# A change to a kernel

A Trainium2 kernel in raw Bass. Each change is traced through the code before it is run; then its result is given, and at the end why.

## The inputs

From the reference program:

~~~python
kernel_name = 'mk_recurrent_d2_jaxref_r8_6437e5'
~~~

The reference program's inputs, by name, type and shape:

~~~text
L0_attn_hidden_states: float32 [4, 1024, 256]
L0_attn_Wq: float32 [256, 256]
L0_attn_bq: float32 [256]
L0_attn_Wk: float32 [128, 256]
L0_attn_bk: float32 [128]
L0_attn_Wv: float32 [128, 256]
L0_attn_bv: float32 [128]
L0_attn_Wo: float32 [256, 256]
L0_attn_bo: float32 [256]
L0_attn_rand_matrix: float32 [8, 16]
L0_ffn_wg: float32 [8, 256]
L0_ffn_w1: float32 [8, 256, 352]
L0_ffn_w2: float32 [8, 176, 256]
L1_attn_Wq: float32 [256, 256]
L1_attn_bq: float32 [256]
L1_attn_Wk: float32 [256, 256]
L1_attn_bk: float32 [256]
L1_attn_Wv: float32 [256, 256]
L1_attn_bv: float32 [256]
L1_attn_Wo: float32 [256, 256]
L1_attn_bo: float32 [256]
L1_ffn_gate_w: float32 [16, 256]
L1_ffn_expert_gate_up: float32 [16, 352, 256]
L1_ffn_expert_down: float32 [16, 256, 176]
L1_ffn_shared_gate_up: float32 [1408, 256]
L1_ffn_shared_down: float32 [256, 704]
L1_ffn_shared_gate_vec: float32 [1, 256]
~~~

## The kernel

This version passes the check below. Parts that the changes do not touch are left out, as marked.

~~~python
from contextlib import ExitStack, contextmanager
import concourse.bass as bass
# ... lines 3 to 9 stand in the diff
P = 128
BATCH, SEQ, HID = 4, 1024, 256
TOKENS = BATCH * SEQ
TILES = TOKENS // P
KT = HID // P
CHUNK = 512
CHUNKS = TOKENS // CHUNK
TPC = CHUNK // P
HEADS, D = 16, 16
KV_HEADS = 8
# ... lines 20 to 22 left out
POS_TILES = SEQ // P
EPS = 1e-5
NEG = -1e30
# ... lines 26 to 33 left out
HALF = MID // 2
WU = 2 * MID
# ... lines 36 to 40 left out
GH = 4
GROUPS = HEADS // GH
STRIP, VW = 32, D + 1
QK_TILES = 2 * HID // P
STACK = P - 2
APART = 4
ROUNDS = GROUPS * BATCH
SPAN = SEQ // CHUNK
@contextmanager
def phase(nc, shared=None):
    if shared is not None:
        yield shared
        return
    with ExitStack() as ctx:
        ctx.callback(nc.all_engine_barrier)
        with nc.Block() as block:
            yield ctx, block
# ... lines 58 to 61 left out
class Steps:
    def __init__(self, eng, sem):
        self.eng, self.sem, self.n, self.base = eng, sem, 0, 0
    def link(self, ins):
        self.n += 1
        ins.then_inc(self.sem, 1)
        self.eng.wait_ge(self.sem, self.base + self.n)
def three_passes(pe, out, w_hi, w_lo, x_hi, x_lo, kt, first=True, last=True, check=False):
    n = 0
    for k in range(kt):
        for w, x in ((w_hi, x_hi), (w_hi, x_lo), (w_lo, x_hi)):
            ins = pe.matmul(out, w(k), x(k), start=first and n == 0, stop=last and n == 3 * kt - 1,
                            skip_group_check=check)
            n += 1
    return ins
# ... lines 77 to 84 left out
def split_weights(nc, tag, pairs, loads, scale=(), shared=None):
    with phase(nc, shared) as (ctx, block):
# ... lines 87 to 90 left out
        @block.sync
        def _(sp):
            for dst, src in loads:
                sp.dma_start(dst, src).then_inc(w_in, 16)
        @block.vector
        def _(dve):
            dve.wait_ge(w_in, 16 * len(loads))
            for dst, src, factor in scale:
                dve.tensor_scalar(dst, src, factor, None, ALU.mult).then_inc(scaled, 1)
# ... lines 100 to 133 left out
    for shape in shapes:
# ... lines 135 to 142 left out
class Routing:
    def __init__(self, nc, ctx, tag, logits, E, TOP, guard, NT, owned, tile_ids, pos, wts, te):
        T = TILES
        def sb(name, shape, dt=F32):
            return ctx.enter_context(nc.sbuf_tensor(f"{tag}_{name}", shape, dt))
# ... lines 148 to 153 left out
        self.logits, self.tile_ids, self.pos, self.wts, self.te = logits, tile_ids, pos, wts, te
# ... lines 155 to 158 left out
        self.need, self.whole, self.more, self.ends, self.base = (sb(x, [P, E]) for x in ("need", "whole", "more", "ends", "base"))
# ... lines 160 to 172 left out
    def sum_prefixes(self, pe, bank, before, every):
        pe.wait_ge(self.cum_done, 1)
        pe.matmul(bank[:, 0:self.E], before, self.cum[:, TILES - 1, :], start=True, stop=True)
        pe.matmul(bank[:, self.E:2 * self.E], every, self.cum[:, TILES - 1, :], start=True, stop=True).then_inc(self.prefix_done, 1)
    def pieces(self, dve, bank):
        T, E, TOP = TILES, self.E, self.TOP
        r = Steps(dve, self.steps)
        logits, left, used, cum, same, rank, wts = self.logits, self.left, self.used, self.cum, self.same, self.rank, self.wts
        top, one, total, need, whole, more, ends, base = (self.top, self.one, self.total, self.need, self.whole, self.more, self.ends,
                                                          self.base)
        def over(x):
            return x.unsqueeze(2).broadcast_to([P, T, E])
        def soften(part):
            if part == 0:
                r.link(dve.tensor_reduce(top[:, :], logits[:, :, 0:E], AX.X, ALU.max))
            if part == 1:
                dve.tensor_tensor(left[:, :, :], logits[:, :, 0:E], over(top[:, :]), ALU.subtract).then_inc(self.shifted, 1)
            if part == 2:
                dve.wait_ge(self.soft_done, 1)
                r.link(dve.tensor_reduce(total[:, :], left[:, :, :], AX.X, ALU.add))
                r.link(dve.reciprocal(total[:, :], total[:, :]))
            if part == 3:
                r.link(dve.tensor_tensor(left[:, :, :], left[:, :, :], over(total[:, :]), ALU.mult))
                dve.wait_ge(self.rank_done, E)
        def choose(k, part):
            sk = same[k][:, :, :]
            r3 = rank[:, :].unsqueeze(1).broadcast_to([P, T, E])
            if part == 0:
                r.link(dve.tensor_reduce(wts[:, :, k], left[:, :, :], AX.X, ALU.max))
            if part == 1:
                r.link(dve.tensor_tensor(sk, left[:, :, :], over(wts[:, :, k]), ALU.is_equal))
            if part == 2:
                r.link(dve.tensor_tensor(sk, sk, r3, ALU.mult))
            if part == 3:
                r.link(dve.tensor_reduce(one[:, :], sk, AX.X, ALU.max))
            if part == 4:
                r.link(dve.tensor_tensor(sk, over(one[:, :]), r3, ALU.is_equal))
            if part == 5 and k:
                r.link(dve.tensor_tensor(used[:, :, :], same[0][:, :, :] if k == 1 else used[:, :, :], sk, ALU.add))
            if part == 6 and k < TOP - 1:
                r.link(dve.scalar_tensor_tensor(left[:, :, :], sk, -4.0, left[:, :, :], ALU.mult, ALU.add))
        def add_up(part):
            if part == 0:
                r.link(dve.tensor_copy(cum[:, :, :], used[:, :, :]))
            else:
                d = 1 << part - 1
                pairs = cum[:, :, :].rearrange("p (a b) e -> p a b e", b=2 * d)
                r.link(dve.tensor_tensor(pairs[:, :, d:2 * d, :], pairs[:, :, d:2 * d, :],
                                         pairs[:, :, d - 1:d, :].broadcast_to([P, T // (2 * d), d, E]), ALU.add))
                if 2 * d == T:
                    dve.sem_inc(self.cum_done, 1)
        def place(part):
            if part == 0:
                r.link(dve.tensor_reduce(total[:, :], wts[:, :, :], AX.X, ALU.add))
                if self.guard:
                    r.link(dve.tensor_scalar(total[:, :], total[:, :], self.guard, None, ALU.add))
                r.link(dve.reciprocal(total[:, :], total[:, :]))
                r.link(dve.tensor_tensor(wts[:, :, :], wts[:, :, :], total[:, :].unsqueeze(2).broadcast_to([P, T, TOP]), ALU.mult))
            if part == 1:
                dve.wait_ge(self.prefix_done, 1)
                r.link(dve.tensor_copy(self.prefix[:, :], bank[:, 0:2 * E]))
                dve.sem_inc(self.prefix_out, 1)
                r.link(dve.tensor_scalar(need[:, :], self.prefix[:, E:2 * E], 1.0 / P, None, ALU.mult))
                r.link(dve.tensor_scalar(whole[:, :], need[:, :], ROUND, ROUND, ALU.add, ALU.subtract))
            if part == 2:
                r.link(dve.tensor_tensor(more[:, :], need[:, :], whole[:, :], ALU.is_gt))
                r.link(dve.tensor_tensor(need[:, :], whole[:, :], more[:, :], ALU.add))
                r.link(dve.tensor_scalar(need[:, :], need[:, :], 1.0, None, ALU.max))
                r.link(dve.tensor_copy(ends[:, :], need[:, :]))
            if part == 3:
                d = 1
                while d < E:
                    pairs = ends[:, :].rearrange("p (a b) -> p a b", b=2 * d)
                    r.link(dve.tensor_tensor(pairs[:, :, d:2 * d], pairs[:, :, d:2 * d],
                                             pairs[:, :, d - 1:d].broadcast_to([P, E // (2 * d), d]), ALU.add))
                    d *= 2
            if part == 4:
                r.link(dve.tensor_tensor(base[:, :], ends[:, :], need[:, :], ALU.subtract))
                r.link(dve.scalar_tensor_tensor(base[:, :], base[:, :], float(P), self.prefix[:, 0:E], ALU.mult, ALU.add))
            if part == 5:
                r.link(dve.tensor_tensor(cum[:, :, :], cum[:, :, :], used[:, :, :], ALU.subtract))
            if part == 6:
                r.link(dve.tensor_tensor(cum[:, :, :], cum[:, :, :], base[:, :].unsqueeze(1).broadcast_to([P, T, E]), ALU.add))
            k, half = divmod(part - 7, 2)
            if part >= 7 and half == 0:
                r.link(dve.tensor_tensor(same[k][:, :, :], same[k][:, :, :], cum[:, :, :], ALU.mult))
            if part >= 7 and half == 1:
                r.link(dve.tensor_reduce(self.pos_f[:, :, k], same[k][:, :, :], AX.X, ALU.add))
                if k == TOP - 1:
                    dve.tensor_copy(self.pos[:, :, :], self.pos_f[:, :, :]).then_inc(self.slots_done, 1)
        def owners(part):
            first, last = self.NT * part // self.OWNED, self.NT * (part + 1) // self.OWNED
            n = last - first
            mine = self.owner[:, 0:n * E].rearrange("p (n e) -> p n e", e=E)
            r.link(dve.tensor_tensor(mine, self.tile_ids[:, first:last].unsqueeze(2).broadcast_to([1, n, E]),
                                     ends[0:1, :].unsqueeze(1).broadcast_to([1, n, E]), ALU.is_ge))
# ... lines 269 to 284 left out
def scatter(pool, routing, rows, xs_dram, sent, m):
# ... lines 286 to 290 left out
    pool.indirect_dma_start(xs_dram, bass.IndirectOffsetOnAxis(routing.pos[:, t, k:k + 1], 0), rows[:, t, :], None).then_inc(sent[i], 16)
def first_attention(nc, a, x_v, x_sb, rows, mean_rstd, xs_dram, logits, w_raw, w_all, bias, cos, sin, rblk, ident,
                    before, every, tile_ids, o_dram, pos, wts, te, sent):
    NQ, NQK, NV = HEADS * D, QK_HEADS * D, KV_HEADS * D
    BATCHED, GROUP, PAIR = 4, 4, 2
    BESIDE, RING = 3 * POS_TILES, 18
    QUADS, PAIRS = TILES // GROUP, TILES // PAIR
    with phase(nc) as (ctx, block):
        def sem(name):
            return new_semaphore(nc, ctx, f"fa_{name}")
        def sb(name, shape, dt=F32):
            return ctx.enter_context(nc.sbuf_tensor(f"fa_{name}", shape, dt))
# ... lines 303 to 345 left out
        def _(sp):
            def fill(g):
                sp.dma_start(x_sb[:, GROUP * g:GROUP * (g + 1), :],
                             x_v[GROUP * g:GROUP * (g + 1)].rearrange("t p n -> p t n")).then_inc(x_in[g], 16)
            def empty(layer, t):
                wide = EMPTY[layer]
                sp.dma_start(xs_dram[layer].rearrange("(p t) n -> p t n", p=P)[:, bass.ds(t * wide, wide), :],
                             blank[:, :].unsqueeze(1).broadcast_to([P, wide, HID])).then_inc(emptied[layer], 16)
# ... lines 354 to 366 left out
            sp.dma_start(before, a["before"]).then_inc(sums_in, 16)
            sp.dma_start(every, a["every"]).then_inc(sums_in, 16)
            sp.dma_start(tile_ids, a["tile_ids"].rearrange("(a n) -> a n", a=1)[:, 0:SLOTS1]).then_inc(ids_in, 16)
# ... lines 370 to 376 left out
        def _(dve):
            route = routing.pieces(dve, psT[0])
            def statistics(g):
# ... lines 380 to 384 left out
                dve.tensor_scalar(some, some, EPS, None, ALU.add).then_inc(eps_done, 1)
# ... lines 386 to 436 left out
            def sine_sums(t, i, b):
# ... lines 438 to 440 left out
                dve.tensor_reduce(A[:, i % 2, :, :], apart[:, i % 2, :, :, :], AX.X, ALU.add).then_inc(A_done, 1)
# ... lines 442 to 479 left out
        def _(act):
# ... lines 481 to 543 left out
            act.dma_start(ident[:], a["ident"]).then_inc(ident_in, 16)
# ... lines 545 to 554 left out
        def _(pool):
            def rotate(t, i, b):
# ... lines 557 to 568 left out
                pool.tensor_tensor(rot[:, i % 2, :], rot_a[:, i % 2, :], rot_b[:, i % 2, :], ALU.add).then_inc(rot_done, 1)
# ... lines 570 to 583 left out
        def _(pe):
# ... lines 585 to 588 left out
            def transpose(q):
# ... lines 590 to 592 left out
                for t in range(PAIR * q, PAIR * (q + 1)):
                    for k in range(KT):
                        at = (t - PAIR * q) * HID + k * P
                        ins = pe.transpose(psT[q % 2][:, at:at + P], rows[:, t, k * P:(k + 1) * P], ident[:])
                ins.then_inc(xT_done, 1)
            def project(t, i, b):
# ... lines 599 to 610 left out
                ins = pe.matmul(psV[:, 0:NV], ones[:], b_two[:, NQK:NQK + NV], start=False, stop=True, skip_group_check=True)
                if t < PAIRS:
                    for j, s in enumerate(range(PAIR * t, PAIR * (t + 1))):
                        ins = three_passes(pe, psV[:, NV + j * E0:NV + (j + 1) * E0], lambda k: x_hi(s, k), lambda k: x_lo(s, k),
                                           lambda k: w_all[0][:, k, NQK + NV:], lambda k: w_all[1][:, k, NQK + NV:], KT, check=True)
                ins.then_inc(v_done, 1)
            def transpose_rotated(t, i, b):
# ... lines 618 to 620 left out
                for k in range(NQK // P):
                    ins = pe.transpose(psR[:, k * P:(k + 1) * P], rot[:, i % 2, k * P:(k + 1) * P], ident[:])
                ins.then_inc(rotT_done, 1)
            def random_projection(t, i, b):
# ... lines 625 to 627 left out
                for k in range(NQK // P):
                    ins = pe.matmul(psP[:, k * 64:(k + 1) * 64], rotT[:, i % 2, k * P:(k + 1) * P], rblk[:],
                                    start=k == 0, stop=True, skip_group_check=True)
                ins.then_inc(p_done, 1)
            def sum_groups(t, i, b):
# ... lines 633 to 635 left out
                for g in range(KV_HEADS):
                    ins = pe.matmul(psO[i % 2][:, 0:NQ], ident[:], weighed[:, i % 2, g, :], start=g == 0, stop=g == KV_HEADS - 1)
                ins.then_inc(sums_done, 1)
# ... lines 639 to 654 left out
class Buffers:
    RAW, SB, XR, YR = 2, 4, 4, 4
# ... lines 657 to 675 left out
        self.X, = spans(arena, (2, KT, CHUNK))
# ... lines 677 to 680 left out
def project_beside_experts(nc, tag, o_tile, scale, s_keep, s_dram, w_dram, E, NT, te, w_hi, w_lo, xs_dram, ys_dram, ident, bufs,
                           load_first=None, load_last=None):
    XR, YR, RAW, OB, SB = bufs.XR, bufs.YR, bufs.RAW, bufs.OB, bufs.SB
    LAG, PAIR = 2, TILES // E
# ... lines 685 to 687 left out
    with phase(nc) as (ctx, block):
        def sem(name):
            return new_semaphore(nc, ctx, f"{tag}_{name}")
        def sb(name, shape, dt=F32):
            return ctx.enter_context(nc.sbuf_tensor(f"{tag}_{name}", shape, dt))
# ... lines 693 to 751 left out
        def _(pe):
            owners = {}
            def load_owner(t, i, b):
                _, values = nc.values_load_multi_w_load_instructions(te[0:1, t:t + 1], (pe.engine,), min_val=0, max_val=E - 1,
# ... lines 756 to 762 left out
            def transpose_o(t):
# ... lines 764 to 766 left out
                for k in range(KT):
                    ins = pe.transpose(psT[at % 2][:, k * P:(k + 1) * P], o_st[:, t % OB, k * P:(k + 1) * P], ident[:])
                ins.then_inc(oT_done, 1)
            def project(t):
# ... lines 771 to 773 left out
                for k in range(KT):
                    ins = pe.matmul(psY[at % 2][:, 0:HID], oT[:, t % PAIR, k * P:(k + 1) * P], wo[:, k, :], start=k == 0, stop=k == KT - 1)
                ins.then_inc(s_done, 1)
            def transpose(t, i, b):
                pe.wait_ge(x_in[i % XR], (t - i % XR) * 4 + 16)
                free(turns_T, place_T["x", t], xlo_done, oT_out)
                for k in range(KT):
                    ins = pe.transpose(psT[i % 2][:, k * P:(k + 1) * P], xs[:, i % XR, k * P:(k + 1) * P], ident[:])
                ins.then_inc(xT_done, 1)
            def up(t, i, b):
# ... lines 784 to 790 left out
                for k in range(KT):
                    for x, w in ((x_hi, w_hi), (x_hi, w_lo), (x_lo, w_hi)):
                        ins = pe.matmul(psU[i % 2][:, 0:WU], x[:, i % 2, k * P:(k + 1) * P],
# ... lines 794 to 796 left out
                ins.then_inc(up_done, 1)
            def transpose_h(t, i, b):
# ... lines 799 to 801 left out
                for k in range(2):
                    ins = pe.transpose(psH[i % 2][0:HALF, k * P:(k + 1) * P], h[:, i % 2, k * HALF:(k + 1) * HALF], ident[:])
                ins.then_inc(hT_done, 1)
            def down(t, i, b):
# ... lines 806 to 809 left out
                for k in range(2):
                    first = KT * WU + k * HID
                    for x, w in ((h_hi, w_hi), (h_hi, w_lo), (h_lo, w_hi)):
                        ins = pe.matmul(psY[i % 2][:, 0:HID], x[:, i % 2, k * P:(k + 1) * P],
# ... lines 814 to 816 left out
                ins.then_inc(down_done, 1)
# ... lines 818 to 864 left out
        def _(dve):
# ... lines 866 to 885 left out
            def beside(n):
                for t in projected(n - 1):
# ... lines 888 to 890 left out
                    dst = s_sb[:, t % SB, :] if s_keep is None else s_keep[:, t, :]
                    dve.scalar_tensor_tensor(dst, psY[place_Y["o", t] % 2][:, 0:HID], scale, bo, ALU.mult, ALU.add).then_inc(s_out, 1)
# ... lines 893 to 897 left out
def gather(pool, y_dram, pos, dst, tile, TOP, got):
    for k in range(TOP):
        pool.indirect_dma_start(dst[:, k, :], None, y_dram, bass.IndirectOffsetOnAxis(pos[:, tile, k:k + 1], 0)).then_inc(got, 16)
def gate_and_project(nc, y_dram, pos, wts, got, x_sb, s_sb, x1_dram, mean_rstd, logits, w_qk, w_vr, bias_qk, bias_v, ident,
                     qk_dram, v_dram, xt_dram, shared=None):
    BUFS, RING, KEPT = 4, 3, 8
    R, BASE, QK_LAG = len(got), 8, 5
    assert BUFS == TPC == QK_TILES and R == BUFS
    NV = HID + RW1
    with phase(nc, shared) as (ctx, block):
        def sem(name):
            return new_semaphore(nc, ctx, f"gp_{name}")
        def sb(name, shape, dt=F32):
            return ctx.enter_context(nc.sbuf_tensor(f"gp_{name}", shape, dt))
# ... lines 912 to 949 left out
        def _(dve):
            def combine(t):
                dve.wait_ge(first_done, t + 1)
                a = c[:, t % BUFS, :]
                dve.scalar_tensor_tensor(a, y[:, t % R, 1, :], wts[:, t, 1:2], a, ALU.mult, ALU.add).then_inc(comb_done, 1)
            def residual(t):
                dve.wait_ge(mul_done, t + 1)
                dve.tensor_tensor(x_sb[:, t, :], s_sb[:, t, :], x_sb[:, t, :], ALU.add).then_inc(sum_done, 1)
                dve.wait_ge(sum_done, t + 1)
                count(dve, t)
                if t % TPC == TPC - 1:
                    some = mean_rstd[:, t - TPC + 1:t + 1, 1]
                    dve.wait_ge(aggr_step, t + 1)
                    dve.tensor_scalar(some, some, EPS, None, ALU.add).then_inc(eps_done, 1)
# ... lines 964 to 977 left out
            def values(t):
                dve.wait_ge(v_done, t + 1)
                if t >= BUFS:
                    dve.wait_ge(v_stored[t % BUFS], t // BUFS * 16)
                dve.tensor_tensor(v_st[:, t % BUFS, :, 0:D], psV[t % 2][:, 0:HID].rearrange("p (h d) -> p h d", d=D),
                                  bias_v[:].rearrange("p (h d) -> p h d", d=D), ALU.add).then_inc(v_out, 1)
            def qk_low_half(k):
# ... lines 985 to 988 left out
                dve.scalar_tensor_tensor(qk_lo[:, m, :], psK[m][:], bias_qk[:, m:m + 1], qk_hi[:, m, :].bitcast(F32),
                                         ALU.add, ALU.subtract).then_inc(qklo_out, 1)
# ... lines 991 to 994 left out
        def _(act):
            def first(t):
# ... lines 997 to 999 left out
                act.activation(c[:, t % BUFS, :], y[:, t % R, 0, :], ACT.Copy, scale=wts[:, t, 0:1]).then_inc(first_done, 1)
# ... lines 1001 to 1008 left out
            def keep_logits(t):
                act.wait_ge(v_done, t + 1)
                act.wait_ge(v_out, t + 1)
                act.activation(logits[:, t, :], psV[t % 2][:, HID:NV], ACT.Copy).then_inc(logits_out, 1)
# ... lines 1013 to 1029 left out
        @block.tensor
        def _(pe):
            def transpose(t):
# ... lines 1033 to 1035 left out
                for k in range(KT):
                    ins = pe.transpose(psT[t % 2][:, k * P:(k + 1) * P], x_sb[:, t, k * P:(k + 1) * P], ident[:])
                ins.then_inc(xT_done, 1)
# ... lines 1039 to 1044 left out
            def features(k):
                g, m = divmod(k, QK_TILES)
# ... lines 1047 to 1054 left out
        @block.sync
        def _(sp):
# ... lines 1057 to 1064 left out
            def store_v(t):
                sp.wait_ge(v_out, t + 1)
                sp.dma_start(v_dram[t], v_st[:, t % BUFS, :, :].rearrange("p h c -> p (h c)")).then_inc(v_stored[t % BUFS], 16)
            def store_qk(k):
                (g, m), b = divmod(k, QK_TILES), k // POS_TILES
                side, rows = m // KT, slice(m % KT * P, m % KT * P + P)
                first = g % SPAN * CHUNK
                sp.wait_ge(qklo_out, k + 1)
                for half, st in enumerate((qk_hi, qk_lo)):
                    dst = qk_dram[half, side].rearrange("(b g) r n -> b (g r) n", g=GROUPS)[b, rows, first:first + CHUNK]
                    sp.dma_start(dst, st[:, m, :].bitcast(F32)).then_inc(qk_stored[m], 16)
# ... lines 1076 to 1083 left out
def shared_and_gate(nc, tag, w_dram, xt_dram, y_dram, pos, wts, got, sig, x_dram, s_dram, out_dram, early, shared=None):
    NM = MIDS
    with phase(nc, shared) as (ctx, block):
        def sem(name):
            return new_semaphore(nc, ctx, f"{tag}_{name}")
        def sb(name, shape, dt=F32):
            return ctx.enter_context(nc.sbuf_tensor(f"{tag}_{name}", shape, dt))
        R, raw, X = len(got), early.w_raw, early.X
        w_hi, w_lo = sb("w_hi", [P, NM, WT], F32R), sb("w_lo", [P, NM, WT], F32R)
        X_hi, X_lo = sb("X_hi", [P, 2, KT, CHUNK], F32R), sb("X_lo", [P, 2, KT, CHUNK], F32R)
        h = sb("h", [P, 2, CHUNK])
        h_hi, h_lo = sb("h_hi", [P, 2, CHUNK], F32R), sb("h_lo", [P, 2, CHUNK], F32R)
# ... lines 1096 to 1098 left out
        psG, psU = ([ctx.enter_context(nc.psum_tensor(f"{tag}_{n}{i}", [P, CHUNK], F32)) for i in range(2)] for n in ("psG", "psU"))
        psY = [ctx.enter_context(nc.psum_tensor(f"{tag}_psY{i}", [P, TPC, HID], F32)) for i in range(2)]
# ... lines 1101 to 1108 left out
        @block.sync
        def _(sp):
            def features(g):
                if g >= 2:
                    sp.wait_ge(xlo_done, (g - 1) * KT)
                for k in range(KT):
                    sp.dma_start(X[:, g % 2, k, :], xt_dram[g, :, k]).then_inc(xt_in[g % 2][k], 16)
            def residual(t):
                g, q = divmod(t, TPC)
                if g >= 2:
                    sp.wait_ge(stored[g % 2][q], 16 * (g // 2))
                for src, dst in ((x_dram, xt), (s_dram, stt)):
                    sp.dma_start(dst[:, g % 2, q, :], src[t]).then_inc(g_in[g % 2][q], 16)
            def store(t):
                g, q = divmod(t, TPC)
# ... lines 1124 to 1139 left out
        @block.gpsimd
        def _(pool):
            for t in range(TILES):
                if t >= R:
                    pool.wait_ge(part_done, (t - R + 1) * (TOP1 - 1))
                gather(pool, y_dram, pos, y[:, t % R, :, :], t, TOP1, got[t % R])
        @block.scalar
        def _(act):
# ... lines 1148 to 1150 left out
            def features_high(g, k):
# ... lines 1152 to 1154 left out
                act.activation(X_hi[:, g % 2, k, :], X[:, g % 2, k, :], ACT.Copy).then_inc(xhi_done, 1)
# ... lines 1156 to 1167 left out
            def first(t):
# ... lines 1169 to 1171 left out
                act.activation(c[:, t % TPC, :], y[:, t % R, 0, :], ACT.Copy, scale=wts[:, t, 0:1]).then_inc(first_done, 1)
# ... lines 1173 to 1192 left out
        @block.vector
        def _(dve):
# ... lines 1195 to 1197 left out
            def features_low(g, k):
                dve.wait_ge(xhi_done, g * KT + k + 1)
                dve.tensor_tensor(X_lo[:, g % 2, k, :], X[:, g % 2, k, :], X_hi[:, g % 2, k, :].bitcast(F32), ALU.subtract)\
# ... lines 1201 to 1211 left out
            def parts(t):
                dve.wait_ge(first_done, t + 1)
                a = c[:, t % TPC, :]
                for k in range(1, TOP1):
                    dve.scalar_tensor_tensor(a, y[:, t % R, k, :], wts[:, t, k:k + 1], a, ALU.mult, ALU.add).then_inc(part_done, 1)
                    dve.wait_ge(part_done, t * (TOP1 - 1) + k)
            def collect(t):
                dve.wait_ge(y_done, t // TPC + 1)
                a = c[:, t % TPC, :]
                dve.scalar_tensor_tensor(a, psY[t // TPC % 2][:, t % TPC, :], sig[:, t:t + 1], a, ALU.mult, ALU.add)\
                   .then_inc(comb_done, 1)
            def finish(t):
                g, q = divmod(t, TPC)
# ... lines 1225 to 1229 left out
                dve.tensor_tensor(x, x, s, ALU.add).then_inc(sum_done, 1)
# ... lines 1231 to 1251 left out
        @block.tensor
        def _(pe):
            def up(g, j):
# ... lines 1255 to 1261 left out
                for half, out in ((0, psG[b]), (1, psU[b])):
                    col = lambda k: (half * KT + k) * P
                    ins = three_passes(pe, out[:, :], lambda k: w_hi[:, j, col(k):col(k) + P], lambda k: w_lo[:, j, col(k):col(k) + P],
                                       lambda k: X_hi[:, g % 2, k, :], lambda k: X_lo[:, g % 2, k, :], KT)
                ins.then_inc(up_done, 1)
            def down(g, j):
# ... lines 1268 to 1271 left out
                for m in range(TPC):
                    ins = three_passes(pe, psY[g % 2][:, m, :], lambda k: h_hi[:, b, m * P:(m + 1) * P],
                                       lambda k: h_lo[:, b, m * P:(m + 1) * P],
                                       lambda k: w_hi[:, j, 2 * KT * P:WT], lambda k: w_lo[:, j, 2 * KT * P:WT], 1,
                                       first=j == 0 and m % 2 == 0, last=j == NM - 1, check=True)
                ins.then_inc(down_done, 1)
                if j == NM - 1:
                    pe.wait_ge(down_done, n + 1)
                    pe.sem_inc(y_done, 1)
            for n in range(N + 1):
                if n < N:
# ... lines 1283 to 1291 stand in the diff
        def sb(name, shape, dt=F32):
            return ctx.enter_context(nc.sbuf_tensor(f"ca_{name}", shape, dt))
        QS, KS = sb("QS", [P, SLOTS, GH, SEQ], F32R), sb("KS", [P, SLOTS, GH, SEQ], F32R)
        one_rows = sb("one_rows", [2, P])
        VA = sb("VA", [P, SLOTS, POS_TILES, GH * VW])
        PT = sb("PT", [P, PTS, GH, CHUNK])
        units = [(qt, k0, w, h0, min(CHUNK // w, GH)) for qt in range(POS_TILES)
                 for k0, w in [(k, min(CHUNK, (qt + 1) * P - k)) for k in range(0, (qt + 1) * P, CHUNK)]
                 for h0 in range(0, GH, min(CHUNK // w, GH))]
        NU = len(units)
        steps = [(c, kt, max(kt * P - c * CHUNK, 0)) for c in range(SPAN) for kt in range((c + 1) * TPC)]
        NS = len(steps)
        cut_steps = [s for s, (c, kt, _) in enumerate(steps) if kt * P >= c * CHUNK]
        WHOLE, FIRST = 7, NU * 7 // 16
        ahead = [list(range(FIRST + (NU - FIRST) * s // WHOLE, FIRST + (NU - FIRST) * (s + 1) // WHOLE)) if s < WHOLE else
                 list(range(FIRST * (s - WHOLE) // (NS - WHOLE), FIRST * (s - WHOLE + 1) // (NS - WHOLE))) for s in range(NS)]
        assert NS * GH % SLOTS == 0 and NS % PTS == 0
        COPY, TURN, USE = (WHOLE - 1, 2), (WHOLE + 2, 3), (WHOLE + 3, 4)
        last_step = [max(s for s, (c, _, _) in enumerate(steps) if c == cc) for cc in range(SPAN)]
        part = sb("part", [P, SPAN, GH, POS_TILES])
        maxima = sb("maxima", [P, GH, POS_TILES])
        NR = GH * POS_TILES
        m_f, m_hi, m_lo = sb("m_f", [NR, P]), sb("m_hi", [NR, P], F32R), sb("m_lo", [NR, P], F32R)
# ... lines 1315 to 1320 stand in the diff
        psS = [ctx.enter_context(nc.psum_tensor(f"ca_psS{i}", [P, CHUNK], F32)) for i in range(BANKS)]
        psO = ctx.enter_context(nc.psum_tensor("ca_psO", [P, CHUNK], F32))
        psX = ctx.enter_context(nc.psum_tensor("ca_psX", [P, CHUNK], F32))
        (ones_done, zeros_done, filled, unit_done, unit_out, whole_done, mT_done, m_neg, mhi_done, mlo_done, s_done, exp_done, cut_done, pv_done,
         ot_out, oT_done, sum_done, o_out, m_kept, blank_done) = (sem(x) for x in (
             "ones_done", "zeros_done", "filled", "unit_done", "unit_out", "whole_done", "mT_done", "m_neg", "mhi_done", "mlo_done",
             "s_done", "exp_done", "cut_done", "pv_done", "ot_out", "oT_done", "sum_done", "o_out", "m_kept", "blank_done"))
        stack_in = [sem(f"stack_in{i}") for i in range(SLOTS)]
        m_in = [sem(f"m_in{i}") for i in range(SLOTS)]
        ao_stored = [sem("ao_stored0"), sem("ao_stored1")]
        LOADS = 5
        routing = Routing(nc, ctx, "r1", logits, E1, TOP1, 0.0, SLOTS1, 5, tile_ids, pos, wts, te)
        PIECES, PREFIX = routing.PIECES, routing.PREFIX
        FRONT = PREFIX % NS + NS - WHOLE + 1
        PREFIXED, PREFIX_STEP = divmod(PREFIX - FRONT - 1, NS)
        assert PREFIXED >= 1 and USE[1] < PREFIX_STEP < WHOLE - 1
        FIRST_SENT, SENT = -(-(PIECES - FRONT) // NS) + 1, [1, 1, 1, 9, 1, 1, 1, 1]
        assert FIRST_SENT + -(-TILES * TOP1 // sum(SENT)) <= ROUNDS
        gate_done, k_blank = sem("gate_done"), sem("k_blank")
        def piece_at(n, s):
            at = n * NS + s + FRONT
            return at if at < PIECES else None
# ... lines 1343 to 1349 stand in the diff
                slot = n % SLOTS
                if n >= SLOTS:
                    sp.wait_ge(s_done, (n - SLOTS + 1) * (GH * NS))
                rows = qk_dram[:, :, n, :, :].rearrange("c s (r h) n -> s r c (h n)", h=GH)
                for half in range(2):
                    sp.dma_start(QS[half:P:APART, slot, :, :].rearrange("p h n -> p (h n)").bitcast(F32),
                                 rows[0, :, half:half + 1, :].broadcast_to([D, 2, GH * SEQ])).then_inc(stack_in[slot], 16)
                    sp.dma_start(KS[half:P:APART, slot, :, :].rearrange("p h n -> p (h n)").bitcast(F32), rows[1])\
                        .then_inc(stack_in[slot], 16)
                if n >= SLOTS:
                    sp.wait_ge(pv_done, (n - SLOTS + 1) * NS)
                values = v_dram.rearrange("(b t) p (g c) -> b g p t c", t=POS_TILES, g=GROUPS)
                sp.dma_start(VA[:, slot, :, :], values[n // GROUPS, n % GROUPS]).then_inc(stack_in[slot], 16)
            def maxima_rows(n, slot):
                sp.wait_ge(mlo_done, n + 1)
                for r, m in enumerate((m_hi, m_lo)):
                    sp.dma_start(m_dram[r], m[:, :].bitcast(F32)).then_inc(m_kept, 16)
                sp.wait_ge(m_kept, n * 32 + 32)
                sp.dma_start(QS[STACK:P, slot, :, :].rearrange("r h n -> r (h n)").bitcast(F32),
                             m_dram.rearrange("r m p -> r (m p)")).then_inc(m_in[slot], 16)
            def output(n, c):
                sp.wait_ge(o_out, n * SPAN + c + 1)
                sp.dma_start(ao_dram[n, c * TPC:(c + 1) * TPC, :, :].rearrange("t p c -> p t c"),
# ... lines 1373 to 1378 left out
            for n in range(SLOTS):
# ... lines 1380 to 1382 left out
                if n < SLOTS - 1:
                    pull(n)
                if n == 0:
                    sp.wait_ge(filled, 2)
                sp.dma_start(KS[STACK:P, n, :, :].rearrange("r h (c n) -> r (h c) n", n=P).bitcast(F32),
                             one_rows[:, :].unsqueeze(1).broadcast_to([2, GH * POS_TILES, P])).then_inc(ones_done, 16)
            maxima_rows(0, 0)
            for n in range(ROUNDS):
                if n + SLOTS - 1 < ROUNDS:
                    pull(n + SLOTS - 1)
                if n:
                    output(n - 1, 1)
                if n + 1 < ROUNDS:
                    maxima_rows(n + 1, (n + 1) % SLOTS)
# ... lines 1397 to 1402 left out
        @block.gpsimd
        def _(pool):
            pool.memset(one_rows[:, :], 1.0).then_inc(filled, 1)
            pool.memset(waited[:, :], 0.0).then_inc(filled, 1)
            routing.ranks(pool)
            for slot in range(1, SLOTS):
                for stack in (QS, KS):
                    pool.memset(stack[:, slot, :, :].bitcast(F32), 0.0).then_inc(zeros_done, 1)
            pool.wait_ge(filled, 2)
            def cuts(n):
                for d, s in enumerate(cut_steps):
                    off = steps[s][2]
                    pool.wait_ge(exp_done, n * (GH * NS) + GH * s + GH)
                    diagonal = PT[:, s % PTS, :, off:off + P]
                    pool.tensor_tensor(waited[:, s % PTS:s % PTS + 1], waited[:, PTS:], waited[:, PTS:], ALU.mult).then_inc(cut_done, 1)
                    pool.affine_select(out=diagonal, in_=diagonal, compare_op=ALU.is_ge, fill=0.0, base=0,
                                       pattern=[[0, GH], [1, P]], channel_multiplier=-1).then_inc(cut_done, 1)
# ... lines 1420 to 1425 left out
            for s in sent:
                pool.wait_ge(s, 16 * TILES * TOP1 // len(sent))
        @block.vector
        def _(dve):
            route = routing.pieces(dve, psX)
            def unit(n, u):
                qt, k0, w, h0, nh = units[u]
# ... lines 1433 to 1441 stand in the diff
                if n:
                    dve.wait_ge(mT_done, n)
                dve.tensor_copy(maxima[:, :, 0:TPC], lower[:, :, 0:TPC]).then_inc(whole_done, 1)
                dve.tensor_tensor(maxima[:, :, TPC:], lower[:, :, TPC:], upper, ALU.max).then_inc(whole_done, 1)
            def negate(n):
                dve.wait_ge(mT_done, n + 1)
# ... lines 1448 to 1454 left out
            def slot_of_last(n):
                dve.wait_ge(s_done, (n - 1) * (GH * NS) + 1)
            def collect(n, c):
                dve.wait_ge(pv_done, n * NS + last_step[c] + 1)
                dve.tensor_copy(OT[:, :], psO[:, :]).then_inc(ot_out, 1)
            def divide(n, c):
# ... lines 1461 to 1466 left out
                dve.tensor_tensor(o_sb[:, c, :, :, :], o4[:, :, :, 0:D], rsum[:, :, :].unsqueeze(3).broadcast_to([P, TPC, GH, D]),
# ... lines 1468 to 1483 left out
                    route(piece_at(n, s))
                for k in todo[1:]:
                    unit(*k)
                if s == WHOLE - 1 and n + 1 < ROUNDS:
                    whole(n + 1)
            dve.memset(KS[:, 0, :, :].bitcast(F32), 0.0).then_inc(k_blank, 1)
# ... lines 1490 to 1495 stand in the diff
            negate(0)
            for u in range(FIRST):
                unit(1, u)
            for n in range(ROUNDS):
                for s in range(NS):
                    step(n, s)
            collect(ROUNDS - 1, 1)
            divide(ROUNDS - 1, 1)
        @block.scalar
        def _(act):
            def exps(n):
                for s, (c, kt, off) in enumerate(steps):
                    if n * NS + s >= PTS:
                        act.wait_ge(pv_done, n * NS + s - (PTS - 1))
                    for h in range(GH):
                        act.wait_ge(s_done, n * (GH * NS) + GH * s + h + 1)
                        act.activation(PT[:, s % PTS, h, off:CHUNK], psS[(GH * s + h) % BANKS][:, off:CHUNK], ACT.Exp)\
                           .then_inc(exp_done, 1)
            act.activation(sig, logits[:, :, E1], ACT.Sigmoid).then_inc(gate_done, 1)
            routing.exponentials(act)
            for n in range(ROUNDS):
                exps(n)
        @block.tensor
        def _(pe):
            def unit(n, u):
                (qt, k0, w, h0, nh), slot = units[u], n % SLOTS
# ... lines 1522 to 1535 stand in the diff
                if n >= 2:
                    pe.wait_ge(o_out, (n - 1) * SPAN)
                if n == PREFIXED + 1:
                    pe.wait_ge(routing.prefix_out, 1)
                pe.transpose(psX[0:NR, 0:P], maxima[:, :, :].rearrange("p h t -> p (h t)"), ident[:, :]).then_inc(mT_done, 1)
            def scores(n, s, h):
                c, kt, off = steps[s]
                tile, slot = GH * s + h, n % SLOTS
                if tile >= BANKS or n:
                    pe.wait_ge(exp_done, n * (GH * NS) + tile - (BANKS - 1))
                pe.matmul(psS[tile % BANKS][:, off:CHUNK], KS[:, slot, h, kt * P:(kt + 1) * P],
                          QS[:, slot, h, c * CHUNK + off:(c + 1) * CHUNK], start=True, stop=True).then_inc(s_done, 1)
            def values(n, s):
                (c, kt, off), slot = steps[s], n % SLOTS
                if s in cut_steps:
                    pe.wait_ge(cut_done, (n * len(cut_steps) + cut_steps.index(s)) * 2 + 2)
                else:
                    pe.wait_ge(exp_done, n * (GH * NS) + GH * s + GH)
                if kt == 0 and (n or c):
                    pe.wait_ge(ot_out, n * SPAN + c)
                for h in range(GH):
                    ins = pe.matmul(psO[STRIP * h:STRIP * h + VW, off:CHUNK], VA[:, slot, kt, VW * h:VW * (h + 1)],
                                    PT[:, s % PTS, h, off:CHUNK], start=kt == 0, stop=s == last_step[c],
                                    tile_position=(0, STRIP * h), skip_group_check=True)
                ins.then_inc(pv_done, 1)
            def transpose_out(n, c):
# ... lines 1562 to 1568 left out
                for q in range(TPC):
                    ins = pe.transpose(psX[:, q * P:(q + 1) * P], OT[:, q * P:(q + 1) * P], ident[:, :])
                ins.then_inc(oT_done, 1)
            def step(n, s):
# ... lines 1573 to 1578 left out
                    unit(*k)
                if s == TURN[1] and n:
                    transpose_out(n - 1, 1)
                if s == TURN[0]:
                    transpose_out(n, 0)
                if n == PREFIXED and s == PREFIX_STEP:
                    pe.wait_ge(o_out, n * SPAN)
# ... lines 1586 to 1594 stand in the diff
            for u in range(NU):
                unit(0, u)
            transpose_maxima(0)
            pe.wait_ge(stack_in[1], 16 * LOADS)
            for u in range(FIRST):
                unit(1, u)
            for n in range(ROUNDS):
                pe.wait_ge(m_in[n % SLOTS], (n // SLOTS + 1) * 16)
                for s in range(NS):
# ... lines 1604 to 1610 stand in the diff
    x_v = a["x"].rearrange("(t p) n -> t p n", p=P)
    out_v = out.rearrange("b (t p) n -> (b t) p n", p=P)
    def dram(name, shape):
        return nc.dram_tensor(name, shape, F32, kind="Internal").ap()
    s1_dram = dram("s1_scratch", [TILES, P, HID])
    o_dram = dram("o_scratch", [BATCH, HEADS, SEQ, D])
    qk_dram = dram("qk_scratch", [2, 2, ROUNDS, GH * D, SEQ])
    v_dram = dram("v_scratch", [TILES, P, HEADS * VW])
    m_dram = dram("m_scratch", [2, GH * POS_TILES, P])
    ao_dram = dram("ao_scratch", [ROUNDS, POS_TILES, P, GH * D])
    x1_dram = dram("x1_scratch", [TILES, P, HID])
    xt_dram = dram("xt_scratch", [CHUNKS, P, KT, CHUNK])
    xs_dram = [dram(f"xs{n}_scratch", [EMPTY[n] * TILES * P, HID]) for n in range(2)]
    ys_dram = [dram(f"ys{n}_scratch", [s * P, HID]) for n, s in enumerate((SLOTS0, SLOTS1))]
    ao_rows = ao_dram.rearrange("(b g) t p n -> b t p g n", g=GROUPS)
    def o_tile(t):
        return ao_rows[t // POS_TILES, t % POS_TILES]
    with ExitStack() as top:
        def sb(ctx, name, shape, dt=F32):
            return ctx.enter_context(nc.sbuf_tensor(name, shape, dt))
        ident = sb(top, "ident", [P, P])
        pos = [sb(top, f"pos{n}", [P, TILES, k], mybir.dt.uint32) for n, k in enumerate((TOP0, TOP1))]
        wts = [sb(top, f"wts{n}", [P, TILES, k]) for n, k in enumerate((TOP0, TOP1))]
        te = [sb(top, f"te{n}", [1, s], mybir.dt.int32) for n, s in enumerate((SLOTS0, SLOTS1))]
# ... lines 1635 to 1638 left out
        got = [[new_semaphore(nc, top, f"got{n}_{i}") for i in range(4 + 4 * n)] for n in range(2)]
        def row(ap):
            return ap.rearrange("(a n) -> a n", a=1)
        with ExitStack() as held:
            mean_rstd = sb(held, "mean_rstd", [P, TILES, 2])
            logits = sb(held, "logits", [P, TILES, RW1])
            before, every = sb(held, "before", [P, P]), sb(held, "every", [P, P])
            tile_ids = sb(held, "tile_ids", [1, SLOTS1])
            with ExitStack() as first:
                with ExitStack() as c3:
# ... lines 1649 to 1653 left out
                        first_attention(nc, a, x_v, x_sb, xn, mean_rstd, xs_dram, logits[:, :, 0:E0], w_raw, w_all, bias_raw, cos, sin, rblk,
                                        ident, before[:], every[:], tile_ids[:, :], o_dram, pos[0], wts[0], te[0][:, :], sent[0])
# ... lines 1656 to 1659 left out
                with ExitStack() as c2:
# ... lines 1661 to 1664 left out
                    project_beside_experts(nc, "f0", o_tile0, SHARE, s0, None, a["ffn0"], E0, SLOTS0, te[0], w_hi, w_lo, xs_dram[0],
                                           ys_dram[0], ident, bufs, lambda sp: bufs.load(sp, o_tile0, a["wo0"], a["bo0"], a["ffn0"]))
# ... lines 1667 to 1672 left out
                with phase(nc) as middle:
                    split_weights(nc, "w1", [(w_raw[:, :, 0:2 * HID], wqk[0][:], wqk[1][:]),
                                             (w_raw[:, :, 2 * HID:], wvr[0][:], wvr[1][:])],
                                  [(w_raw[:], a["wqkvr1"]), (b_raw[:], a["bias_qk1"]),
                                   (bias_v[:], a["bias_v1"].partition_broadcast(P))],
                                  scale=[(w_raw[:, :, 0:HID], w_raw[:, :, 0:HID], 0.25), (bias_qk[:, 0:KT], b_raw[:, 0:KT], 0.25),
                                         (bias_qk[:, KT:QK_TILES], b_raw[:, KT:QK_TILES], 1.0)], shared=middle)
# ... lines 1680 to 1687 stand in the diff
            w_hi, w_lo = sb(c, "ffn1_hi", [P, E1, WE], F32R), sb(c, "ffn1_lo", [P, E1, WE], F32R)
            def load_shared(sp):
                for g in range(2):
                    for k in range(KT):
                        sp.dma_start(early.X[:, g, k, :], xt_dram[g, :, k]).then_inc(early.xt_in[g][k], 16)
                for w in range(early.WB):
                    sp.dma_start(early.w_raw[:, w, :], a["shared1"][w]).then_inc(early.w_in[w], 16)
# ... lines 1695 to 1715 stand in the diff
    import concourse.bacc as bacc
    from concourse.bass_utils import run_bass_kernel_spmd
    w = {k: np.asarray(v) for k, v in inputs.items()}
    def kmajor(m):
        return np.ascontiguousarray(m.reshape(KT, P, -1).transpose(1, 0, 2))
    def per_expert(up, down):
# ... lines 1722 to 1734 left out
    a = {"x": w["L0_attn_hidden_states"].reshape(TOKENS, HID), "ident": np.eye(P, dtype=np.float32)}
# ... lines 1736 to 1747 left out
    a["before"], a["every"] = np.triu(np.ones((P, P), np.float32), 1), np.ones((P, P), np.float32)
    a["tile_ids"] = np.arange(SLOTS1, dtype=np.float32)
# ... lines 1750 to 1766 left out
~~~

## The check

Each version is built for the chip and then run in the instruction-level simulator with its race detector on. The run must end, and the outputs must be finite and agree with the reference within bounds. A version can fail by a data race, a semaphore race, a deadlock, NaN or inf, wrong values, a read of memory that it has not written, or a refusal by the build. The simulator fills memory that was never written with NaN and refuses most reads of bytes that still belong to an earlier tile.

## Change 1, to the kernel above

~~~diff
--- before.py
+++ after.py
@@ -3,7 +3,6 @@
 from concourse import mybir
 F32 = mybir.dt.float32
 F32R = mybir.dt.float32r
-BF16 = mybir.dt.bfloat16
 ALU = mybir.AluOpType
 ACT = mybir.ActivationFunctionType
 AX = mybir.AxisListType
@@ -1283,9 +1282,9 @@
                     up(*divmod(n, NM))
                 if n:
                     down(*divmod(n - 1, NM))
-def causal_attention(nc, qk_dram, v_dram, ident, mask_qk, ident_b, m_dram, ao_dram, logits, before, every, tile_ids, pos, wts, te,
+def causal_attention(nc, qk_dram, v_dram, ident, mask_row, m_dram, ao_dram, logits, before, every, tile_ids, pos, wts, te,
                      sig, rows, xs_dram, sent, early, o_tile, wo_dram, bo_dram, w_dram):
-    SLOTS, PTS, LAG = 3, 3, 2
+    SLOTS, PTS, LAG = 3, 4, 3
     with phase(nc) as (ctx, block):
         def sem(name):
             return new_semaphore(nc, ctx, f"ca_{name}")
@@ -1315,6 +1314,7 @@
         OT = sb("OT", [P, CHUNK])
         rsum = sb("rsum", [P, TPC, GH])
         waited = sb("waited", [1, PTS + 1])
+        masked_row = sb("masked_row", [P, 3, CHUNK])
         o_sb = sb("o_sb", [P, 2, TPC, GH, D])
         BANKS = 3
         psM = [ctx.enter_context(nc.psum_tensor(f"ca_psM{i}", [P, CHUNK], F32)) for i in range(BANKS)]
@@ -1343,7 +1343,7 @@
         @block.gpsimd
         def _(pool):
             pool.memset(QS[:, 0, :, :].bitcast(F32), 0.0).then_inc(zeros_done, 1)
-        masked = masks(nc, ident_b, mask_qk, (ctx, block))
+        masked = masks(nc, mask_row, (ctx, block))
         @block.sync
         def _(sp):
             def pull(n):
@@ -1433,9 +1433,15 @@
                 dve.wait_ge(unit_done, n * NU + u + 1)
                 if u == 0 and n:
                     dve.wait_ge(whole_done, n * 2)
-                dst = part[:, k0 // CHUNK, h0:h0 + nh, qt]
-                dve.tensor_reduce(dst, psM[(n * NU + u) % BANKS][:, 0:nh * w].rearrange("p (h k) -> p h k", h=nh), AX.X, ALU.max)\
-                   .then_inc(unit_out, 1)
+                bank = psM[(n * NU + u) % BANKS]
+                if k0 + w == (qt + 1) * P:
+                    for h in range(nh):
+                        ins = dve.tensor_tensor_reduce(masked_row[:, (n * NU + u) % BANKS, h * w:(h + 1) * w], bank[:, h * w:(h + 1) * w], mask_row[:, CHUNK - w:CHUNK], 1.0, NEG,
+                                                       ALU.add, ALU.max, part[:, k0 // CHUNK, h0 + h, qt:qt + 1])
+                    ins.then_inc(unit_out, 1)
+                else:
+                    dve.tensor_reduce(part[:, k0 // CHUNK, h0:h0 + nh, qt], bank[:, 0:nh * w].rearrange("p (h k) -> p h k", h=nh), AX.X,
+                                      ALU.max).then_inc(unit_out, 1)
             def whole(n):
                 dve.wait_ge(unit_out, n * NU + NU)
                 lower, upper = part[:, 0, :, :], part[:, 1, :, TPC:]
@@ -1490,6 +1496,7 @@
             dve.memset(psO[:, :], 0.0).then_inc(blank_done, 1)
             for at in range(FRONT):
                 route(at)
+            dve.wait_ge(masked, 1)
             for u in range(NU):
                 unit(0, u)
             whole(0)
@@ -1522,14 +1529,9 @@
                 bank = psM[(n * NU + u) % BANKS]
                 if n * NU + u >= BANKS:
                     pe.wait_ge(unit_out, n * NU + u - (BANKS - 1))
-                diag = k0 + w == (qt + 1) * P
                 for h in range(nh):
                     ins = pe.matmul(bank[:, h * w:(h + 1) * w], QS[0:STACK, slot, h0 + h, qt * P:(qt + 1) * P],
-                                    KS[0:STACK, slot, h0 + h, k0:k0 + w], start=True, stop=not diag, skip_group_check=True)
-                if diag:
-                    mask = mask_qk[:, P:2 * P].unsqueeze(1).broadcast_to([P, nh, P])
-                    ins = pe.matmul(bank[:, 0:nh * w].rearrange("p (h k) -> p h k", h=nh)[:, :, w - P:w], ident_b[:, :], mask,
-                                    start=False, stop=True, skip_group_check=True)
+                                    KS[0:STACK, slot, h0 + h, k0:k0 + w], start=True, stop=True, skip_group_check=True)
                 ins.then_inc(unit_done, 1)
             def transpose_maxima(n):
                 pe.wait_ge(whole_done, n * 2 + 2)
@@ -1586,9 +1588,9 @@
                     routing.sum_prefixes(pe, psX, before, every)
                 if s == WHOLE and n + 1 < ROUNDS:
                     transpose_maxima(n + 1)
-                if n * NS + s >= LAG:
-                    values(*divmod(n * NS + s - LAG, NS))
-            pe.wait_ge(masked, 2)
+                if n * NS + s >= LAG and (n * NS + s) % 2:
+                    for m in range(n * NS + s - LAG, n * NS + s - LAG + 2):
+                        values(*divmod(m, NS))
             pe.wait_ge(ones_done, 16 * SLOTS)
             pe.wait_ge(stack_in[0], 16 * LOADS)
             pe.wait_ge(blank_done, 1)
@@ -1604,7 +1606,7 @@
                     if s == WHOLE and n + 2 < ROUNDS:
                         pe.wait_ge(stack_in[(n + 2) % SLOTS], ((n + 2) // SLOTS + 1) * (16 * LOADS))
                     step(n, s)
-            for s in range(NS - LAG, NS):
+            for s in range(NS - LAG + 1, NS):
                 values(ROUNDS - 1, s)
             transpose_out(ROUNDS - 1, 1)
 def build(nc, a, out):
@@ -1680,8 +1682,8 @@
                     gate_and_project(nc, ys_dram[0], pos[0], wts[0], got[0], x_sb, s0, x1_dram, mean_rstd, logits, wqk, wvr, bias_qk,
                                      bias_v, ident, qk_dram, v_dram, xt_dram, middle)
             with ExitStack() as c:
-                ident_b, mask_qk = sb(c, "ident_b", [P, P], BF16), sb(c, "mask_qk", [P, 2 * P], BF16)
-                causal_attention(nc, qk_dram, v_dram, ident, mask_qk, ident_b, m_dram, ao_dram, logits, before[:], every[:],
+                mask_row = sb(c, "mask_row", [P, CHUNK])
+                causal_attention(nc, qk_dram, v_dram, ident, mask_row, m_dram, ao_dram, logits, before[:], every[:],
                                  tile_ids[:, 0:SLOTS1], pos[1], wts[1], te[1][:, :], sig[:, :], x_sb, xs_dram[1], sent[1], early,
                                  o_tile, a["wo1"], a["bo1"], a["ffn1"])
         with ExitStack() as c:
@@ -1695,21 +1697,17 @@
             project_beside_experts(nc, "f1", o_tile, 1.0, None, s1_dram, a["ffn1"], E1, SLOTS1, te[1], w_hi, w_lo, xs_dram[1], ys_dram[1],
                                    ident, early, load_last=load_shared)
         shared_and_gate(nc, "g1", a["shared1"], xt_dram, ys_dram[1], pos[1], wts[1], got[1], sig, x1_dram, s1_dram, out_v, early)
-def masks(nc, ident_b, mask_qk, shared=None):
+def masks(nc, mask_row, shared=None):
     with phase(nc, shared) as (ctx, block):
         filled = new_semaphore(nc, ctx, "mk_filled")
         done = new_semaphore(nc, ctx, "mk_done")
         @block.gpsimd
         def _(pool):
-            for m in (ident_b, mask_qk):
-                pool.memset(m[:, :], 0.0).then_inc(filled, 1)
-            pool.wait_ge(filled, 2)
-            pool.affine_select(out=ident_b[:, :], in_=ident_b[:, :], compare_op=ALU.not_equal, fill=1.0, base=0,
-                               pattern=[[-1, P]], channel_multiplier=1).then_inc(done, 1)
-            diagonal = mask_qk[:, P:2 * P]
+            pool.memset(mask_row[:, :], 0.0).then_inc(filled, 1)
+            pool.wait_ge(filled, 1)
+            diagonal = mask_row[:, CHUNK - P:CHUNK]
             pool.affine_select(out=diagonal, in_=diagonal, compare_op=ALU.is_ge, fill=NEG, base=0,
                                pattern=[[-1, P]], channel_multiplier=1).then_inc(done, 1)
-            pool.wait_ge(done, 2)
     return done
 def kernel(**inputs):
     import numpy as np
~~~

### Trace

1. The diff, hunk by hunk.
- `BF16` removed.
- `causal_attention` takes `mask_row`; `PTS` 3→4, `LAG` 2→3, so `PT` has four slots and `waited` is [1, 5].
- New `masked_row` [P, 3, 512] fp32.
- `masks` builds one row; `masked` counts fewer increments.
- DVE `unit`: diagonal units use `tensor_tensor_reduce` per head from `psM`, with `mask_row`, into `masked_row` and `part`.
- DVE waits `masked` 1 before its units.
- PE `unit`: mask matmul removed.
- PE issues `values` in pairs on odd steps and drops `wait_ge(masked, 2)`.
- Tail loop starts at `NS - LAG + 1`.
- Caller allocates `mask_row` [P, 512] fp32 in place of two bf16 tensors.

2. Constants. `SPAN` = 2 and `TPC` = 4 give 4 + 8 = 12 steps, so `NS` = 12. `ROUNDS` = 16. The assertion needs 48 % 3 = 0 and 12 % 4 = 0; both hold. Global step g = 12n + s, and since 12 is even, odd g means odd s.

3. Are all values issued once? g=3 issues 0 and 1, g=5 issues 2 and 3, g=13 issues 10 and 11, g=191 issues 188 and 189. The tail is `range(10, 12)` of round 15, which is 190 and 191. That makes 192, in order, so `pv_done` keeps its meaning.

4. Can PE and ACT wait on each other? ACT at g ≥ 4 waits `pv_done` ≥ g - 3, meaning values 0..g-4. PE's last score of step g waits for `exp_done` 4g + 1, so it needs the first exponential of step g. Before step g with g even, PE has issued values through g-3. With g odd it has issued them through g-4, exactly what is needed. Example g=5: ACT wants `pv_done` 2, and values 0 and 1 went out at g=3. Example g=191: it wants 188, and values through 187 went out at g=189. The pair itself needs exponentials of g-2, whose scores are already issued. No cycle here.

5. PT reuse. Exponential g overwrites slot g%4, last read by values g-4; the wait `n * NS + s - (PTS - 1)` covers it. In `cuts`, `s % PTS` agrees because 12 % 4 = 0. Values wait for `cut_done` on steps 0..3 and 8..11. `waited` column s%4 is reused only after an exponential that followed `pv_done`, which followed `cut_done`; its source column `waited[:, PTS:]` is index 4 and the memset fills all five.

6. `psO` and the collects. `COPY` = (6, 2), `TURN` = (9, 3), `USE` = (10, 4). Values (n,4) is issued at s=7 and waits `ot_out` 2n+1. `collect(n, 0)` at DVE step 6 needs `pv_done` 12n+4, and value 3 went out at s=5. At s=7 `transpose_maxima(n+1)` comes first on PE and waits for `whole(n + 1)`, at the end of DVE step 6. DVE needs nothing from PE beyond step 6 for that. Across the round boundary, values 10 and 11 go out at s=1 of the next round. `collect(n-1, 1)` at DVE step 2 needs `pv_done` 12n. Values (n,0) at s=3 waits `ot_out` 2n. `transpose_out(n-1,1)` at s=3 follows that collect and `divide` comes at 4. `PREFIX_STEP` is at most 5 and waits `o_out` 2n, produced at DVE step 4. The order is acyclic. The inner lines of DVE `step` are left out; only the step numbers are used.

7. Loads. `pull(n+2)` waits `s_done` 48n and `pv_done` 12n. The value completing this is issued at s=1 of round n; PE waits on that stack only at s=7. `maxima_rows(n+1)` follows and is needed at round n+1. Closed. The final `collect(15,1)` gets `pv_done` 192 from the tail.

8. Mask contents. The pool zeroes 512 columns, waits `filled` 1, then `affine_select` on columns 384..511 keeps where p - j ≥ 0 and puts -1e30 elsewhere. The columns `qt*P:...` of `QS` are the queries, and they lie on the partitions of the output bank, so this is causal. `mask_row[:, CHUNK - w:CHUNK]` places the diagonal at the last 128 of w columns. For w=384 it is columns 128..511: 256 zeros, then the triangle. For w=128 it is only the triangle. Correct.

9. Who waits for the mask? One increment of `done` is made, and `dve.wait_ge(masked, 1)` stands before the first `unit(0, u)`. PE no longer reads any mask. Did the lost PE wait guard anything else? PE still waits `stack_in[0]`, `ones_done` and `blank_done`. The wait that orders `QS` slot 0's memset before its load lies in left-out lines of `sp` and was not on PE.

10. `tensor_tensor_reduce` operands. Input 0 is PSUM fp32, input 1 SBUF fp32, output SBUF, accumulator [P, 1] in SBUF. The Trainium skill's PSUM page limits a VectorE instruction to one PSUM tensor input, and there is one. The maximum starts from -1e30, and each row has at least the unmasked key j = p or a full column. (score + mask) × 1.0 is right whichever place the scale applies. The builder's signature is not printed; the eight positional arguments read consistently as output, two inputs, scale, seed, two operations and accumulator.

11. `masked_row` bounds and reuse. nh·w ≤ 512 always: w=128 gives 4 heads, 256 gives 2, 384 and 512 give 1. Unit U writes slot U%3. Is the write ordered after unit U-3's? PE's unit U waits `unit_out` U-2, so units 0..U-3 are complete, and DVE waits `unit_done` U+1. That chain closes the write-write pair. Heads in one unit use disjoint columns.

12. Only the last head increments `unit_out`. Could an earlier head's `part` write be unfinished when `whole` reads, or its bank read be live when PE rewrites? The Trainium skill's TensorE page calls VectorE's queue strict FIFO, and its VectorE page says a following operation starts after the pipe drains. The later instruction's completion therefore implies the earlier ones'. `whole` waits `unit_out` n·NU + NU. The `part` rewrite of the next round waits `whole_done` 2n at u=0.

13. PSUM units. Each head's matmul has `start=True, stop=True` into its own columns, and nothing accumulates afterwards, so bit clearing over the bank loses no sum. Banks: 3 + 3 + `psO` + `psX` = 8.

14. Space. `PT` grows 8192 bytes, `masked_row` 6144, `mask_row` 2048 - 768 = 1280, `waited` 4: 15,620 bytes more per partition. `QS` and `KS` take 98,304, `PT` 32,768, `x_sb` 32,768, `VA` 6528. Adding the other printed tensors reaches about 187 KB of about 208 KiB. `Buffers` and `Routing` sizes depend on unseen constants, so the total cannot be formed. This stays the real uncertainty.

15. Other uses of `ident_b`, `mask_qk` or `BF16`: every printed one is changed; left-out lines are not judged.

16. Weighing. Counts, slots, ordering and mask geometry close. The riskiest new access is the `masked_row` write of the diagonal unit, closed by `pe.wait_ge(unit_out, n * NU + u - (BANKS - 1))` with the DVE wait on `unit_done`. The residual risks are space and the instruction's build rules. The forecast is that the version should pass.

Verdict before the run: it passes the check (chance of passing: 77 in 100).

### Result

The version passed the check.

## Why change 1 passed

A near version failed with a data race:

~~~text
RaceCondition: Single-core race (core 0)
WRITE(ca_masked_row) without proper synchronization with prior op WRITE(ca_masked_row) which is DVE instruction #1075, but this WRITE is only synchronized with DVE instructions through #1074.
[cut]
~~~

From that version to this one:

~~~diff
--- before.py
+++ after.py
@@ -1315,5 +1315,5 @@
         rsum = sb("rsum", [P, TPC, GH])
         waited = sb("waited", [1, PTS + 1])
-        masked_row = sb("masked_row", [P, CHUNK])
+        masked_row = sb("masked_row", [P, 3, CHUNK])
         o_sb = sb("o_sb", [P, 2, TPC, GH, D])
         BANKS = 3
@@ -1437,5 +1437,5 @@
                 if k0 + w == (qt + 1) * P:
                     for h in range(nh):
-                        ins = dve.tensor_tensor_reduce(masked_row[:, 0:w], bank[:, h * w:(h + 1) * w], mask_row[:, CHUNK - w:CHUNK], 1.0, NEG,
+                        ins = dve.tensor_tensor_reduce(masked_row[:, (n * NU + u) % BANKS, h * w:(h + 1) * w], bank[:, h * w:(h + 1) * w], mask_row[:, CHUNK - w:CHUNK], 1.0, NEG,
                                                        ALU.add, ALU.max, part[:, k0 // CHUNK, h0 + h, qt:qt + 1])
                     ins.then_inc(unit_out, 1)
~~~

The easiest place to break is the scratch output of the diagonal units. `tensor_tensor_reduce` must write `masked_row`, though no printed line reads it, and only a unit's last head increments `unit_out`, so nothing waits between its heads.

The passing version gives each head its own columns, `h * w:(h + 1) * w`, and each unit the slot `(n * NU + u) % BANKS`. A slot returns after three units. Before unit U, PE waits for `unit_out` U - 2, which covers units 0 to U - 3, and DVE then waits for `unit_done` U + 1. That chain orders the two writes of a slot.

The near version wrote `masked_row[:, 0:w]` every time. Its message names a WRITE after the WRITE of DVE instruction #1075, synchronized only through #1074. Likely these are adjacent heads of one unit: `units[0]` has four heads with w = 128. Neighbouring units would overlap too, since unit U is ordered only behind U - 3. Slots alone, or disjoint columns alone, were not run.

The deciding rule comes from the message: two writes of the same bytes on DVE need synchronization, and queue order does not count. The Trainium skill's VectorE page warns similarly that DRAIN is no data-visibility fence, but its measurements are of reads after writes.

The trace in hindsight. The forecast was right. Step 11 decided it: disjoint columns within a unit and the three-unit wait chain between units; the near run confirms that this was the real danger. Step 12 is false in saying "a following operation starts after the pipe drains": the VectorE page says an operation that is not held starts earlier, and that DRAIN is no visibility fence. Its waits, `n * NU + NU` and 2n, are counted correctly. Step 6 rested partly on left-out lines of DVE `step`, step 9 on left-out lines of `sp`, and step 10 inferred the argument order. The pass settles the open doubts of steps 10 and 14 for this build: the instruction was accepted and the space sufficed. Whether in-order completion protects the earlier heads on a chip is not settled by it.

To carry over. When a reduction on DVE gains a scratch output, check that each pair of overlapping scratch writes has between them a wait that covers the earlier write, or an explicit drain, both within one unit's heads and across units, even if nobody reads the scratch.
